# A change to a kernel

A Trainium2 kernel in raw Bass. Each change is traced through the code before it is run; then its result is given, and at the end why.

## The kernel

This version passes the check below. Parts that the changes do not touch are left out, as marked.

~~~python
from contextlib import ExitStack
import concourse.bass as bass
from concourse import mybir
F32 = mybir.dt.float32
BF16 = mybir.dt.bfloat16
U32 = mybir.dt.uint32
ALU = mybir.AluOpType
ACT = mybir.ActivationFunctionType
AX = mybir.AxisListType
ds = bass.ds
P = 128
B = 8
T = 512
N = B * T
NT = N // P
NCH = 2
NS = 16
KC = 4
PAD = KC - 1
RANK = 8
UNITS = 2 * B
XW = T + PAD
# ... lines 23 to 36 left out
SLOT_TILES = -(-SLOTS // P)
# ... lines 38 to 42 left out
HEADS, DK = 16, 8
# ... lines 44 to 53 left out
def setup_stage(nc, x, slots, pack1, W, xT, mod, convW, negA, sel, identb):
    w = lambda name: W[:, OFF1[name][0]:OFF1[name][1]]
    with ExitStack() as ctx:
        sb = lambda name, shape, dt=F32: ctx.enter_context(nc.sbuf_tensor(name, shape, dt))
        sem = lambda name: ctx.enter_context(nc.semaphore(name))
# ... lines 59 to 69 left out
        with nc.Block() as block:
            @block.sync
            def _(sp):
                sp.dma_start(W[:, :], pack1).then_inc(w_loaded, 16)
# ... lines 74 to 82 left out
                        last = nc.tensor.transpose(xps[i % 2][:, k * P:(k + 1) * P], xtok[:, 4 * i + k, :], w("ident"))
# ... lines 84 to 93 left out
            def _(act):
                act.wait_ge(w_loaded, 16)
                nc.scalar.activation(silu_c[:, :], W[:, OFF1["c0"][0]:OFF1["c1"][1]], ACT.Silu).then_inc(silu_ready, 1)
                nc.scalar.activation(negA[:, :], w("a_log"), ACT.Exp).then_inc(prepared, 1)
                act.wait_ge(prepared, 1)
                nc.scalar.mul(negA[:, :], negA[:, :], -1.0).then_inc(prepared, 1)
                nc.scalar.copy(identb[:, :], w("ident")).then_inc(prepared, 1)
            @block.vector
            def _(dve):
                for i in range(NT // 4):
                    dve.wait_ge(xps_ready, i + 1)
                    nc.vector.tensor_copy(xT[:, i * 4 * P:(i + 1) * 4 * P], xps[i % 2][:, :]).then_inc(xT_ready, 1)
# ... lines 106 to 109 left out
                for layer in range(2):
                    nc.vector.tensor_scalar(scales[:, layer, :, 1, :], scales[:, layer, :, 1, :], 1.0, None, ALU.add).then_inc(mod_step, 1)
                    gate = scales[:, layer, :, 2, :]
                    nc.vector.tensor_scalar(gsign[:, layer], gate, 0.0, 2.0, ALU.is_ge, ALU.mult).then_inc(mod_step, 1)
                    nc.vector.scalar_tensor_tensor(gabs[:, layer], gate, -1.0, gate, ALU.mult, ALU.max).then_inc(mod_step, 1)
# ... lines 115 to 117 left out
                    nc.vector.scalar_tensor_tensor(gate, gsign[:, layer], -1.0, gabs[:, layer], ALU.add, ALU.mult).then_inc(mod_step, 1)
            @block.gpsimd
            def _(pool):
# ... lines 121 to 124 left out
                for k in range(KC):
                    nc.gpsimd.tensor_tensor(convW[:, k, :], W[:, OFF1["m_in"][0]:OFF1["m_in"][0] + NCH * P],
                                            w("conv_w")[:, k * NCH * P:(k + 1) * NCH * P], ALU.mult).then_inc(conv_step, 1)
                nc.gpsimd.tensor_copy(sel[:, :, :], w("pick")[0:96, :].unsqueeze(2).to_broadcast([96, 32, P])).then_inc(conv_step, 1)
                pool.wait_ge(zeroed, 16)
def layernorm_stage(nc, tag, W, xT, hT, scale, shift):
    center = W[:, OFF1["center"][0]:OFF1["center"][1]]
    mean = W[:, OFF1["mean"][0]:OFF1["mean"][1]]
    eps = W[:, OFF1["eps"][0]:OFF1["eps"][1]]
    with ExitStack() as ctx:
        sb = lambda name: [ctx.enter_context(nc.sbuf_tensor(f"{tag}_{name}{i}", [P, T], F32)) for i in range(2)]
        ps = lambda name: [ctx.enter_context(nc.psum_tensor(f"{tag}_{name}{i}", [P, T], F32)) for i in range(2)]
        sem = lambda name: ctx.enter_context(nc.semaphore(f"{tag}_{name}"))
        sq, sd, rs, xn = sb("sq"), sb("sd"), sb("rs"), sb("xn")
        xc, var = ps("xc"), ps("var")
        xc_ready, sq_ready, var_ready, sd_ready = sem("xc_ready"), sem("sq_ready"), sem("var_ready"), sem("sd_ready")
        rs_ready, xn_ready, h_ready = sem("rs_ready"), sem("xn_ready"), sem("h_ready")
        with nc.Block() as block:
            @block.tensor
            def _(pe):
                with pe.Fori(0, B // 2) as i:
                    for u in range(2):
                        pe.wait_ge(xn_ready, 2 * i + u + 1)
                        nc.tensor.matmul(xc[u][:, :], center, xT[:, ds((2 * i + u) * T, T)], start=True, stop=True).then_inc(xc_ready, 1)
# ... lines 149 to 152 left out
            def _(act):
                act.sem_inc(h_ready, 2)
                with act.Fori(0, B // 2) as i:
# ... lines 156 to 162 left out
                    for u in range(2):
                        act.wait_ge(xn_ready, 2 * i + u + 3)
                        nc.scalar.activation(hT[:, ds((2 * i + u) * T, T)], xn[u][:, :], ACT.Identity,
                                             bias=shift(2 * i + u), scale=scale(2 * i + u)).then_inc(h_ready, 1)
            @block.vector
            def _(dve):
                dve.sem_inc(xn_ready, 2)
                with dve.Fori(0, B // 2) as i:
                    for u in range(2):
                        dve.wait_ge(sd_ready, 2 * i + u + 1)
                        dve.wait_ge(xn_ready, 2 * i + u + 1)
                        nc.vector.reciprocal(rs[u][:, :], sd[u][:, :]).then_inc(rs_ready, 1)
                        dve.wait_ge(rs_ready, 2 * i + u + 1)
                        dve.wait_ge(h_ready, 2 * i + u + 1)
                        nc.vector.tensor_tensor(xn[u][:, :], xc[u][:, :], rs[u][:, :], ALU.mult).then_inc(xn_ready, 1)
def mamba_inputs_stage(nc, W, hT, XP):
    w = lambda name: W[:, OFF1[name][0]:OFF1[name][1]]
    with ExitStack() as ctx:
        ps = [ctx.enter_context(nc.psum_tensor(f"xp_ps{i}", [P, T], F32)) for i in range(4)]
        sem = lambda name: ctx.enter_context(nc.semaphore(name))
        xp_ps_ready, xp_done, pad_done = sem("xp_ps_ready"), sem("xp_done"), sem("pad_done")
        with nc.Block() as block:
            @block.tensor
            def _(pe):
                with pe.Fori(0, B // 2) as i:
                    for k in range(4):
                        pe.wait_ge(xp_done, 4 * i + k + 1)
                        nc.tensor.matmul(ps[k][:, :], w("w_in")[:, (k % 2) * P:(k % 2 + 1) * P],
                                         hT[:, ds((2 * i + k // 2) * T, T)], start=True, stop=True).then_inc(xp_ps_ready, 1)
            @block.scalar
            def _(act):
                act.sem_inc(xp_done, 4)
                with act.Fori(0, B // 2) as i:
# ... lines 196 to 207 stand in the diff
        ps = lambda name: ctx.enter_context(nc.psum_tensor(name, [P, T], F32))
        sem = lambda name: ctx.enter_context(nc.semaphore(name))
        pre = sb("pre", [P, 4 * T])
        UZ = [sb(f"UZ{i}", [P, 4 * T]) for i in range(2)]
        xd = sb("xd", [P, T])
        ST = [sb(f"ST{i}", [96, T], BF16) for i in range(2)]
        r1 = sb("r1", [96, T])
        m1 = sb("m1", [96, T], BF16)
        xdt = sb("xdt", [P, NCH * T])
# ... lines 217 to 233 stand in the diff
        mult_done, scan_done, dt_ready, du_ready, fin_step, fin_done = (
# ... lines 235 to 257 stand in the diff
                    last = nc.tensor.matmul(pp[0:104, :], w("xproj")[:, c * 104:(c + 1) * 104], chunk(UZ[pv], c), start=c == 0, stop=c == NCH - 1)
            else:
                last = nc.tensor.matmul(pp[:, :], w("dt_w")[96:104, (k - 6) * P:(k - 5) * P], xd[96:104, :], start=True, stop=True)
            last.then_inc(pp_ready, 1)
        def pe_spread(pe, g, s, p, first):
# ... lines 263 to 291 stand in the diff
                if k <= 2:
                    nc.scalar.activation(chunk(pre, k - 1), pp[:, :], ACT.Identity, bias=w("conv_b")[:, k - 1:k]).then_inc(pp_copied, 1)
                else:
                    nc.scalar.activation(chunk(pre, k - 1), pp[:, :], ACT.Identity).then_inc(pp_copied, 1)
            elif k == 5:
                if u is not None:
                    act.wait_ge(split_step, 3 * v)
                nc.scalar.copy(ST[pv][:, :], pp[0:96, :])
                nc.scalar.copy(xd[0:104, :], pp[0:104, :]).then_inc(pp_copied, 1)
            else:
                if u is not None:
# ... lines 303 to 339 stand in the diff
                                    psB[s % 2][:, :].unsqueeze(1).to_broadcast([P, NCH, T]), ALU.mult).then_inc(mult_done, 1)
            for c in range(NCH):
# ... lines 342 to 350 stand in the diff
            nc.vector.scalar_tensor_tensor(DT[pv][:, :], xdt[:, :], 0.0, ab[:, :], ALU.max, ALU.add).then_inc(dt_ready, 1)
# ... lines 352 to 358 stand in the diff
                    if j == NS:
                        dve.wait_ge(du_ready, u + 2)
# ... lines 361 to 384 stand in the diff
        def dve_split(dve, v, pv):
            dve.wait_ge(rest_ready, v + 1)
            nc.vector.tensor_copy(m1[:, :], r1[:, :]).then_inc(split_step, 1)
            dve.wait_ge(split_step, 3 * v + 1)
# ... lines 389 to 445 stand in the diff
                        dve_turn(dve, 2 * i + p, p, True)
                dve_turn(dve, UNITS - 2, 0, True)
# ... lines 448 to 462 stand in the diff
        gated = [ctx.enter_context(nc.sbuf_tensor(f"wo_gated{i}", [P, T], F32)) for i in range(2)]
        sem = lambda name: ctx.enter_context(nc.semaphore(name))
        wo_ready, gated_ready, res_done = sem("wo_ready"), sem("gated_ready"), sem("res_done")
        with nc.Block() as block:
            @block.tensor
            def _(pe):
                with pe.Fori(0, B // 2) as i:
# ... lines 470 to 477 stand in the diff
                with dve.Fori(0, B // 2) as i:
                    for u in range(2):
                        b = 2 * i + u
                        dve.wait_ge(wo_ready, b + 1)
                        dve.wait_ge(res_done, b + 1)
                        nc.vector.tensor_scalar(gated[u][:, :], ps[u][:, :], w("b_out"), gate(b), ALU.add, ALU.mult).then_inc(gated_ready, 1)
            @block.gpsimd
            def _(pool):
                pool.sem_inc(res_done, 2)
                with pool.Fori(0, B // 2) as i:
                    for u in range(2):
                        b = 2 * i + u
                        pool.wait_ge(gated_ready, b + 3)
                        nc.gpsimd.tensor_tensor(xT[:, ds(b * T, T)], xT[:, ds(b * T, T)], gated[u][:, :], ALU.add).then_inc(res_done, 1)
def route_stage(nc, W, W2, pack2, hT, slots, cw, gather_at):
    w = lambda name: W2[:, OFF2[name][0]:OFF2[name][1]]
    with ExitStack() as ctx:
        sb = lambda name, shape, dt=F32: ctx.enter_context(nc.sbuf_tensor(name, shape, dt))
        sem = lambda name: ctx.enter_context(nc.semaphore(name))
        htok = sb("htok", [P, NT, P])
        big = lambda name: sb(name, [P, NT, E0])
        col = lambda name: sb(name, [P, NT])
        lm, ex, sc, key, oh, pos = big("lm"), big("ex"), big("scs"), big("key"), big("oh"), big("pos")
# ... lines 501 to 511 left out
        with nc.Block() as block:
# ... lines 513 to 516 left out
            def _(pe):
# ... lines 518 to 521 left out
                for i in range(NT // 4):
                    if i >= 2:
                        pe.wait_ge(htok_ready, i - 1)
                    for k in range(4):
                        t = 4 * i + k
                        last = nc.tensor.transpose(tps[i % 2][:, k, :], hT[:, t * P:(t + 1) * P], W[:, 0:P])
# ... lines 528 to 533 left out
            def _(act):
                for i in range(NT // 4):
                    act.wait_ge(tps_ready, i + 1)
                    nc.scalar.copy(htok[:, 4 * i:4 * i + 4, :], tps[i % 2][:, :, :]).then_inc(htok_ready, 1)
                act.wait_ge(lm_ready, 1)
                nc.scalar.activation(ex[:, :, :], lm[:, :, :], ACT.Exp).then_inc(ex_ready, 1)
            @block.vector
            def _(dve):
# ... lines 542 to 553 left out
                then(v.tensor_tensor(sc[:, :, :], ex[:, :, :], wide(sm), ALU.mult))
                then(v.tensor_reduce(top[:, :], sc[:, :, :], AX.X, ALU.max))
                then(v.tensor_tensor(key[:, :, :], sc[:, :, :], wide(top), ALU.is_ge))
                then(v.tensor_tensor(key[:, :, :], key[:, :, :], w("ramp").unsqueeze(1).to_broadcast([P, NT, E0]), ALU.mult))
# ... lines 558 to 561 left out
                then(v.tensor_tensor_scan(incl[:, :, :].rearrange("p e t -> p (e t)"), w("not_first"),
                                          tot[:, :, :].rearrange("p e t -> p (e t)"), 0.0, ALU.mult, ALU.add))
                then(v.tensor_tensor(incl[:, :, :], incl[:, :, :], tot[:, :, :], ALU.subtract))
                then(v.tensor_tensor(pos[:, :, :], psP[:, :, :], incl[:, :, :].rearrange("p e t -> p t e"), ALU.add))
                then(v.tensor_tensor(pos[:, :, :], pos[:, :, :], oh[:, :, :], ALU.mult))
                then(v.tensor_reduce(rank[:, :], pos[:, :, :], AX.X, ALU.add))
                then(v.tensor_scalar(ok[:, :], rank[:, :], float(CAP), None, ALU.is_le))
                then(v.tensor_tensor(cw[:, :], top[:, :], ok[:, :], ALU.mult))
                then(v.tensor_scalar(slot[:, :], m8[:, :], float(-CAP), float(E0 * CAP - 1), ALU.mult, ALU.add))
# ... lines 571 to 585 left out
def experts_stage(nc, W, W2, slots, results, w1, b1, w2):
# ... lines 587 to 589 left out
    with ExitStack() as ctx:
        sb = lambda name, shape, dt=F32: ctx.enter_context(nc.sbuf_tensor(name, shape, dt))
        sem = lambda name: ctx.enter_context(nc.semaphore(name))
# ... lines 593 to 609 left out
        src = slots[0:SLOT_TILES * P, :].rearrange("(n p) d -> p n d", p=P)
        with nc.Block() as block:
            @block.sync
            def _(sp):
                for i in range(4):
                    sp.dma_start(stok[:, cuts[i]:cuts[i + 1], :], src[:, cuts[i]:cuts[i + 1], :]).then_inc(s_loaded[i], 16)
                with sp.Fori(0, E0 // 2) as i:
                    for q in range(2):
                        e = 2 * i + q
                        sp.wait_ge(O_ready, RT * e + RT)
                        sp.dma_start(W1R[q][:, :], w1[ds(e * P, P), :]).then_inc(w_loaded[q], 16)
                        sp.dma_start(B1R[q][:, :], b1[ds(e * P, P), :]).then_inc(w_loaded[q], 16)
                        sp.dma_start(W2R[q][:, :, :], w2[ds(e * F0, F0), :].rearrange("(c p) d -> p c d", p=P)).then_inc(w_loaded[q], 16)
            @block.tensor
            def _(pe):
                pe.sem_inc(O_ready, 2 * RT)
                pe.sem_inc(H_ready, 8)
                for g, tiles in enumerate(groups):
                    if tiles[0] in cuts:
                        pe.wait_ge(s_loaded[cuts.index(tiles[0])], 16)
                    if g >= 2:
                        pe.wait_ge(sT_ready, g - 1)
                    for k, t in enumerate(tiles):
                        if t in cuts:
                            pe.wait_ge(s_loaded[cuts.index(t)], 16)
# ... lines 635 to 637 left out
                with pe.Fori(0, E0 // 2) as i:
                    for q in range(2):
                        pe.wait_ge(w_loaded[q], 48 * i + 48)
                        for n, (at, wide) in enumerate(parts):
                            for f in range(NF):
                                k = 16 * i + 8 * q + 4 * n + f
                                pe.wait_ge(hs_ready, k + 1)
                                nc.tensor.matmul(psH[f][:, 0:wide], W1R[q][:, f * P:(f + 1) * P],
                                                 sT[:, ds((2 * i + q) * CAP + at, wide)], start=True, stop=True).then_inc(H_ready, 1)
# ... lines 647 to 656 left out
            def _(act):
                act.sem_inc(hs_ready, 4)
# ... lines 659 to 667 left out
            def _(dve):
# ... lines 669 to 672 left out
                dve.sem_inc(yt_ready, 2)
                with dve.Fori(0, E0 // 2) as i:
                    for q in range(2):
                        for r in range(RT):
                            rows = min(ROWS, CAP - r * ROWS)
                            dve.wait_ge(O_ready, RT * (2 * i + q) + r + 1 + 2 * RT)
                            nc.vector.tensor_tensor(yt[0:rows, ds(((2 * i + q) * RT + r) * P, P)], psO[r % 2][0:rows, :],
                                                    w("b2")[0:rows, ds((2 * i + q) * P, P)], ALU.add).then_inc(yt_ready, 1)
            @block.gpsimd
            def _(pool):
                with pool.Fori(0, E0 // 2) as i:
                    for q in range(2):
                        pool.wait_ge(yt_ready, RT * (2 * i + q + 1) + 2)
                        full = (RT - 1) * ROWS
                        pool.dma_start(results[ds((2 * i + q) * CAP, full), :].rearrange("(r p) d -> p r d", p=ROWS),
                                       yt[0:ROWS, ds((2 * i + q) * RT * P, (RT - 1) * P)].rearrange("p (r d) -> p r d", d=P)).then_inc(stored, 16)
                        pool.dma_start(results[ds((2 * i + q) * CAP + full, CAP - full), :],
                                       yt[0:CAP - full, ds(((2 * i + q) * RT + RT - 1) * P, P)]).then_inc(stored, 16)
                pool.wait_ge(stored, 32 * E0)
def combine_stage(nc, W, results, cw, gather_at, xT, gate):
    with ExitStack() as ctx:
        sb = lambda name, shape, dt=F32: ctx.enter_context(nc.sbuf_tensor(name, shape, dt))
        sem = lambda name: ctx.enter_context(nc.semaphore(name))
        gtok, scaled = sb("gtok", [P, NT, P]), sb("scaled", [P, NT, P])
        ps = [ctx.enter_context(nc.psum_tensor(f"gps{i}", [P, 4 * P], F32)) for i in range(2)]
        gathered = [sem(f"gathered{i}") for i in range(NT // 4)]
        scaled_ready, ps_ready, res_done = sem("scaled_ready"), sem("gps_ready"), sem("g_res_done")
        with nc.Block() as block:
# ... lines 701 to 706 left out
            def _(act):
                for t in range(NT):
                    if t % 4 == 0:
                        act.wait_ge(gathered[t // 4], 64)
                    nc.scalar.activation(scaled[:, t, :], gtok[:, t, :], ACT.Copy, scale=cw[:, t:t + 1]).then_inc(scaled_ready, 1)
# ... lines 712 to 721 left out
            def _(dve):
                for i in range(NT // 4):
                    dve.wait_ge(ps_ready, i + 1)
                    x = xT[:, i * T:(i + 1) * T]
                    nc.vector.scalar_tensor_tensor(x, ps[i % 2][:, :], gate(i), x, ALU.mult, ALU.add).then_inc(res_done, 1)
def attention_stage(nc, W, pack3, scratch, m_scratch, hT, xT, identb, gate):
    w = lambda name: W3[:, OFF3[name][0]:OFF3[name][1]]
    ident = W[:, 0:P]
# ... lines 730 to 734 left out
    with ExitStack() as ctx:
        sb = lambda name, shape, dt=F32: ctx.enter_context(nc.sbuf_tensor("a_" + name, shape, dt))
        ps = lambda name: ctx.enter_context(nc.psum_tensor("a_" + name, [P, T], F32))
        sem = lambda name: ctx.enter_context(nc.semaphore("a_" + name))
# ... lines 739 to 766 left out
        def groups(half):
            first = half * HEADS // 2
            return [(j, first + h, n) for j, n in ((0, 4), (1, 2), (2, 1), (3, 1)) for h in range(0, HEADS // 2, n)]
        NG = len(groups(0))
# ... lines 771 to 836 left out
        def pe_values(pe, t, p, k):
            pe.wait_ge(E_done, UNITS_T * t + 5 * k + 5)
            if k == 0:
                pe.wait_ge(mb_used, 9 if isinstance(t, int) and t == 0 else v_used(t))
# ... lines 841 to 930 left out
        def dve_maxima(dve, n0, t1, half, a, b):
            for g, (j, h0, nh) in enumerate(groups(half)[a:b]):
# ... lines 933 to 935 left out
                src = psM[(half * NG + a + g) % 2][:, 0:nh * (j + 1) * P].rearrange("p (h k) -> p h k", h=nh)
                nc.vector.tensor_reduce(MX[:, j, h0:h0 + nh], src, AX.X, ALU.max).then_inc(M_used, 1)
            if b == NG:
# ... lines 939 to 942 left out
                v.tensor_scalar(NR[:, :, :], MX[:, :, hs], -1.0, None, ALU.mult).then_inc(m_step, 1)
# ... lines 944 to 951 left out
        def dve_use(dve, name, n, t, t2, p1):
            dve.wait_ge(mb_ready, n + 1)
            v = nc.vector
            if name[0] in "qk":
# ... lines 956 to 960 left out
                v.tensor_tensor((TB if swap else TA)[:, :], mb[:, :], w("sin" if swap else "cos"), ALU.mult).then_inc(mb_used, 1)
            elif name == "V":
                v.tensor_copy(VA[p1][:, :, :, 0:DK], mb[:, :].rearrange("p (i h r) -> p i h r", i=QT, r=DK)).then_inc(mb_used, 1)
            elif name[0] == "G":
# ... lines 965 to 968 left out
                v.tensor_tensor(OTK[:, :, 32 * g:32 * g + 32].rearrange("p j (c r) -> p j c r", c=4), o[:, :, :, 0:DK],
                                rec[:, :, :].unsqueeze(3).to_broadcast([P, QT, 4, DK]), ALU.mult).then_inc(mb_used, 1)
# ... lines 971 to 978 left out
            else:
                x = xT[:, ds(t * T, T)]
                v.scalar_tensor_tensor(x, mb[:, :], gate(t), x, ALU.mult, ALU.add).then_inc(mb_used, 1)
        def dve_turn(dve, c):
# ... lines 983 to 993 left out
            for name in TAIL:
                use(name)
                if name == "G3":
                    dve.sem_inc(x_done, 1)
        def pool_rope(pool, b, pb, x, used, used_prev):
            q, at = parts[x][pb], 6 * b + 3 * x
            pool.wait_ge(mb_used, used)
# ... lines 1001 to 1020 left out
        def send_maxima(sp, b, half, used, pb):
            sp.wait_ge(mb_used, used)
# ... lines 1023 to 1027 left out
        with nc.Block() as block:
# ... lines 1029 to 1069 left out
            def _(act):
                act.wait_ge(loaded, 16)
                nc.scalar.copy(mqk[:, :], w("mask_qk")).then_inc(act_init, 1)
                nc.scalar.copy(mkq[:, :], w("mask_kq")).then_inc(act_init, 1)
                nc.scalar.copy(HB[:, :], hT[:, 0:T]).then_inc(hb_ready, 1)
# ... lines 1075 to 1107 left out
def group_route_stage(nc, W4, pack4, hT, identb, spread, cT):
    w = lambda name: W4[:, OFF4[name][0]:OFF4[name][1]]
    with ExitStack() as ctx:
        sb = lambda name, shape, dt=F32: ctx.enter_context(nc.sbuf_tensor("g_" + name, shape, dt))
        sem = lambda name: ctx.enter_context(nc.semaphore("g_" + name))
# ... lines 1113 to 1124 left out
        STEPS = 51
        with nc.Block() as block:
# ... lines 1127 to 1130 left out
            def _(pe):
# ... lines 1132 to 1135 left out
                pe.wait_ge(step, STEPS)
# ... lines 1137 to 1144 left out
            def _(act):
                act.wait_ge(loaded, 16)
                nc.scalar.copy(spread[:, :], w("spread")[0:48, :]).then_inc(spread_ready, 1)
                act.wait_ge(logits_ready, 1)
                nc.scalar.activation(scores[:, :, :], psL[:, :, :], ACT.Sigmoid).then_inc(scores_ready, 1)
                for i in range(NT // 4):
                    act.wait_ge(cps_ready, i + 1)
                    nc.scalar.copy(cT[:, i * T:(i + 1) * T], cps[i % 2][:, :]).then_inc(cT_ready, 1)
# ... lines 1153 to 1207 left out
def group_experts_stage(nc, W4, hT, spread, cT, xT, gate):
    w = lambda name: W4[:, OFF4[name][0]:OFF4[name][1]]
    with ExitStack() as ctx:
        sb = lambda name, n: [ctx.enter_context(nc.sbuf_tensor(f"f_{name}{i}", [P, T], F32)) for i in range(n)]
        ps = lambda name, n: [ctx.enter_context(nc.psum_tensor(f"f_{name}{i}", [P, T], F32)) for i in range(n)]
        sem = lambda name: ctx.enter_context(nc.semaphore("f_" + name))
        SG, HU, HC = sb("SG", 2), sb("HU", 2), sb("HC", 3)
        psG, psU, psC, psY = ps("psG", 2), ps("psU", 2), ps("psC", 2), ps("psY", 2)
        G_ready, U_ready, C_ready, D_done, SG_ready, HU_ready, HC_ready, x_done = (
            sem(n) for n in ("G_ready", "U_ready", "C_ready", "D_done", "SG_ready", "HU_ready", "HC_ready", "x_done"))
        LAG = 2
        with nc.Block() as block:
            @block.tensor
            def _(pe):
                pe.sem_inc(D_done, 3)
                with pe.Fori(0, B // 2) as i:
                    for q in range(2):
                        b = 2 * i + q
                        h = hT[:, ds(b * T, T)]
                        for c in range(FC + LAG):
# ... lines 1228 to 1235 left out
                            if c < RC:
                                nc.tensor.matmul(psC[c % 2][:, :], spread[:, c * P:(c + 1) * P], cT[:, ds(b * T, T)], start=True, stop=True).then_inc(C_ready, 1)
                            d = c - LAG
                            if d >= 0:
# ... lines 1240 to 1242 left out
                                nc.tensor.matmul(psY[q][:, :], w("down_w")[:, d * P:(d + 1) * P], HC[(FC * q + d) % 3][:, :],
                                                 start=d == 0, stop=d == FC - 1).then_inc(D_done, 1)
            @block.scalar
            def _(act):
                act.sem_inc(SG_ready, 2)
# ... lines 1248 to 1255 left out
            def _(dve):
                dve.sem_inc(HU_ready, 2)
                dve.sem_inc(HC_ready, 2)
                dve.sem_inc(x_done, 2)
                with dve.Fori(0, B // 2) as i:
                    for q in range(2):
                        b = 2 * i + q
                        for c in range(FC):
# ... lines 1264 to 1267 left out
                            nc.vector.tensor_tensor(HU[r][:, :], SG[r][:, :], psU[r][:, :], ALU.mult).then_inc(HU_ready, 1)
                            dve.wait_ge(HU_ready, n + 3)
                            dve.wait_ge(D_done, n + 1)
                            if c < RC:
                                dve.wait_ge(C_ready, RC * b + c + 1)
                                nc.vector.tensor_tensor(HC[(FC * q + c) % 3][:, :], HU[r][:, :], psC[c % 2][:, :], ALU.mult).then_inc(HC_ready, 1)
# ... lines 1274 to 1276 left out
                        x = xT[:, ds(b * T, T)]
                        nc.vector.scalar_tensor_tensor(x, psY[q][:, :], gate(b), x, ALU.mult, ALU.add).then_inc(x_done, 1)
def output_stage(nc, W, xT, out):
    w = lambda name: W[:, OFF1[name][0]:OFF1[name][1]]
    with ExitStack() as ctx:
        ps = [ctx.enter_context(nc.psum_tensor(f"out_ps{i}", [P, 4 * P], F32)) for i in range(2)]
        tok = ctx.enter_context(nc.sbuf_tensor("out_tok", [P, NT, P], F32))
        sem = lambda name: ctx.enter_context(nc.semaphore(name))
        out_ps_ready, tok_ready, stored = sem("out_ps_ready"), sem("tok_ready"), sem("stored")
        o = out.rearrange("(n p) d -> p n d", p=P)
        with nc.Block() as block:
            @block.tensor
            def _(pe):
                for i in range(NT // 4):
                    if i >= 2:
                        pe.wait_ge(tok_ready, i - 1)
                    for k in range(4):
                        t = 4 * i + k
                        last = nc.tensor.transpose(ps[i % 2][:, k * P:(k + 1) * P], xT[:, t * P:(t + 1) * P], w("ident"))
                    last.then_inc(out_ps_ready, 1)
            @block.vector
            def _(dve):
                for i in range(NT // 4):
                    dve.wait_ge(out_ps_ready, i + 1)
                    nc.vector.tensor_copy(tok[:, 4 * i:4 * i + 4, :], ps[i % 2][:, :].rearrange("p (k d) -> p k d", k=4)).then_inc(tok_ready, 1)
            @block.sync
            def _(sp):
                for i in range(NT // 4):
                    sp.wait_ge(tok_ready, i + 1)
                    sp.dma_start(o[:, 4 * i:4 * i + 4, :], tok[:, 4 * i:4 * i + 4, :]).then_inc(stored, 16)
                sp.wait_ge(stored, 16 * (NT // 4))
def program(nc, ins, out):
    with ExitStack() as ctx:
        sb = lambda name, shape, dt=F32: ctx.enter_context(nc.sbuf_tensor(name, shape, dt))
        W = sb("W", [P, WIDTH1])
        xT = sb("xT", [P, N])
        mod = sb("mod", [P, 2, 6, B])
        modv = lambda layer, j: (lambda b: mod[:, layer, j, :][:, ds(b, 1)])
        identb = sb("identb", [P, P], BF16)
        with ExitStack() as mamba:
            msb = lambda name, shape, dt=F32: mamba.enter_context(nc.sbuf_tensor(name, shape, dt))
# ... lines 1318 to 1331 stand in the diff
            W2, cw, gather_at = msb("W2", [P, WIDTH2]), msb("cw", [P, NT]), msb("gather_at", [P, NT], U32)
            with nc.sbuf_tensor("hT1", [P, N], F32) as hT:
                layernorm_stage(nc, "ln1", W, xT, hT, modv(0, 4), modv(0, 3))
                route_stage(nc, W, W2, ins["pack2"], hT, slots, cw, gather_at)
            experts_stage(nc, W, W2, slots, results, ins["w1"], ins["b1"], ins["w2"])
            combine_stage(nc, W, results, cw, gather_at, xT, modv(0, 5))
        with nc.sbuf_tensor("hT2", [P, N], F32) as hT:
            layernorm_stage(nc, "ln2", W, xT, hT, modv(1, 1), modv(1, 0))
            attention_stage(nc, W, ins["pack3"], ins["scratch"], ins["m_scratch"], hT, xT, identb, modv(1, 2))
        with ExitStack() as ffn:
            fsb = lambda name, shape, dt=F32: ffn.enter_context(nc.sbuf_tensor(name, shape, dt))
            W4, hT = fsb("W4", [P, WIDTH4]), fsb("hT3", [P, N])
            spread, cT = fsb("spread", [48, RC * P], BF16), fsb("cT", [48, N], BF16)
            layernorm_stage(nc, "ln3", W, xT, hT, modv(1, 4), modv(1, 3))
            group_route_stage(nc, W4, ins["pack4"], hT, identb, spread, cT)
            group_experts_stage(nc, W4, hT, spread, cT, xT, modv(1, 5))
        output_stage(nc, W, xT, out)
def kernel(**inputs):
    import numpy as np
    import concourse.bacc as bacc
    from concourse.bass_utils import run_bass_kernel_spmd
    a = {k: np.asarray(v) for k, v in inputs.items()}
    f = np.float32
    halves = lambda m: np.ascontiguousarray(m.reshape(2, P, -1).transpose(1, 0, 2).reshape(P, -1))
    eye = np.eye(P, dtype=f)
    part = {}
    part["ident"], part["center"] = eye, eye - f(1 / P)
# ... lines 1359 to 1364 left out
    part["conv_b"], part["m_in"] = halves(m["conv_b"]), m["m_in_w"].T
    part["conv_w"] = np.broadcast_to(m["conv_w"][:, 0, :].T.reshape(1, -1), (P, KC * NCH * P))
    xp = m["xproj_w"]
    part["xproj"] = halves(np.concatenate([xp[RANK:]] * 3 + [xp[:RANK]], 0).T)
    dtw = np.zeros((P, NCH * P), f)
    dtw[96:96 + RANK] = m["dt_w"].T
    part["dt_w"], part["dt_b"] = dtw, halves(m["dt_b"])
    part["a_log"], part["d_skip"] = halves(m["A_log"]), halves(m["Dp"])
    part["m_out"], part["w_out"], part["b_out"] = halves(m["m_out_w"].T), m["w_out"].T, m["b_out"][:, None]
# ... lines 1374 to 1397 left out
    part["before"] = np.broadcast_to(np.tril(np.ones((GROUPS, GROUPS), f), -1).reshape(-1), (P, GROUPS * GROUPS))
# ... lines 1399 to 1412 left out
    ins["slots"] = nc.dram_tensor("slots", (SLOT_TILES * P + N, P), F32).ap()
# ... lines 1414 to 1420 left out
~~~

## The check

Each version is built for the chip and then run in the instruction-level simulator with its race detector on. The run must end, and the outputs must be finite and agree with the reference within bounds. A version can fail by a data race, a semaphore race, a deadlock, NaN or inf, wrong values, a read of memory that it has not written, or a refusal by the build. The simulator fills memory that was never written with NaN and refuses most reads of bytes that still belong to an earlier tile.

## Change 1, to the kernel above

~~~diff
--- before.py
+++ after.py
@@ -196,12 +196,12 @@
                     for k in range(4):
                         act.wait_ge(xp_ps_ready, 4 * i + k + 1)
                         src = ps[k][:, :] if k % 2 == 0 else ps[k][:, ::-1]
-                        nc.scalar.activation(XP[:, ds((4 * i + k) * XW + PAD, T)], src, ACT.Identity,
+                        nc.scalar.activation(XP[:, ds((4 * i + k + 1) * XW + PAD, T)], src, ACT.Identity,
                                              bias=w("b_in")[:, k % 2:k % 2 + 1]).then_inc(xp_done, 1)
             @block.gpsimd
             def _(pool):
                 nc.gpsimd.memset(XP[:, :].rearrange("p (u t) -> p u t", t=XW)[:, :, 0:PAD], 0.0).then_inc(pad_done, 1)
-def mamba_stage(nc, W, XP, convW, negA, sel, mo):
+def mamba_stage(nc, W, XP, convW, negA, sel):
     w = lambda name: W[:, OFF1[name][0]:OFF1[name][1]]
     with ExitStack() as ctx:
         sb = lambda name, shape, dt=F32: ctx.enter_context(nc.sbuf_tensor(name, shape, dt))
@@ -217,17 +217,16 @@
         ab = sb("ab", [P, NCH * T])
         DT = [sb(f"DT{i}", [P, NCH * T]) for i in range(2)]
         DU = [sb(f"DU{i}", [P, NCH * T]) for i in range(2)]
-        CS = [sb(f"CS{i}", [P, T]) for i in range(2)]
+        CS = [sb(f"CS{i}", [P, T]) for i in range(4)]
+        DA = [sb(f"DA{i}", [P, NCH * T]) for i in range(4)]
         DB = [sb(f"DB{i}", [P, NCH * T]) for i in range(2)]
-        H = [sb(f"H{i}", [P, T]) for i in range(4)]
-        PR = [sb(f"PR{i}", [P, T]) for i in range(4)]
-        TT = sb("TT", [P, NCH * T])
+        H = [sb(f"H{i}", [P, T]) for i in range(8)]
+        PR = [sb(f"PR{i}", [P, T]) for i in range(8)]
         YZ = sb("YZ", [P, NCH * T])
         psB = [ps("psB0"), ps("psB1")]
-        psC = ps("psC")
-        psD = [ps("psD0"), ps("psD1")]
+        psC = [ps("psC0"), ps("psC1")]
         psY = [ps("psY0"), ps("psY1")]
-        pp = ps("pp")
+        banks = [ps("pp0"), ps("pp1")]
         B_ready, C_ready, Y_done, pp_ready = sem("B_ready"), sem("C_ready"), sem("Y_done"), sem("pp_ready")
         pp_copied, silu_done, softplus_step, cs_ready, dA_ready = (
             sem("pp_copied"), sem("silu_done"), sem("softplus_step"), sem("cs_ready"), sem("dA_ready"))
@@ -235,23 +234,25 @@
             sem("mult_done"), sem("scan_done"), sem("dt_ready"), sem("du_ready"), sem("fin_step"), sem("fin_done"))
         prod_ready, rest_ready, split_step = sem("prod_ready"), sem("rest_ready"), sem("split_step")
         chunk = lambda t, c: t[:, c * T:(c + 1) * T]
-        used = lambda u, k: 8 * u + 7 + k
-        SLOT = {3: 0, 4: 1, 5: 2, 6: 3, 7: 4, 10: 5, 11: 6, 12: 7}
+        ORDER = (1, 2, 0, 3, 4, 5, 6, 7)
+        place = lambda u, k: 0 if isinstance(u, int) and u == UNITS - 1 else ORDER.index(k)
+        used = lambda u, k: 8 * u + 7 + place(u, k)
+        bank = lambda u, k: banks[(k - 1 if u is None else 7 + place(u, k)) % 2]
+        STEPS = {3: (1, 2), 5: (0,), 6: (3,), 7: (4,), 10: (5,), 11: (6,), 12: (7,)}
         def pe_step(pe, k, u, v, pv):
-            if k or u is not None:
-                before = used(u, k) if u is not None else k - 1
-                if u is not None or k > 1:
-                    pe.wait_ge(pp_copied, before)
+            pp = bank(u, k)
+            if u is not None or k > 2:
+                pe.wait_ge(pp_copied, (used(u, k) if u is not None else k - 1) - 1)
             if k == 0:
                 pe.wait_ge(fin_done, u + 1)
                 for c in range(NCH):
                     last = nc.tensor.matmul(pp[:, :], w("m_out")[:, c * P:(c + 1) * P], chunk(YZ, c), start=c == 0, stop=c == NCH - 1)
             elif k in (1, 2):
                 for tap in range(KC):
-                    last = nc.tensor.matmul(pp[:, :], convW[:, tap, (k - 1) * P:k * P], XP[:, ds(v * XW + tap, T)],
+                    last = nc.tensor.matmul(pp[:, :], convW[:, tap, (k - 1) * P:k * P], XP[:, ds((v + 1) * XW + tap, T)],
                                             start=tap == 0, stop=tap == KC - 1)
             elif k in (3, 4):
-                last = nc.tensor.matmul(pp[:, :], w("m_in")[:, (k - 1) * P:k * P], XP[:, ds(v * XW + PAD, T)], start=True, stop=True)
+                last = nc.tensor.matmul(pp[:, :], w("m_in")[:, (k - 1) * P:k * P], XP[:, ds((v + 1) * XW + PAD, T)], start=True, stop=True)
             elif k == 5:
                 pe.wait_ge(silu_done, v + 1)
                 for c in range(NCH):
@@ -263,29 +264,32 @@
             if not first or s >= 2:
                 pe.wait_ge(mult_done, g - 1)
             nc.tensor.matmul(psB[s % 2][:, :], sel[:, s, :], ST[p][:, :], start=True, stop=True).then_inc(B_ready, 1)
-            if not first or s >= 1:
-                pe.wait_ge(cs_ready, g)
-            nc.tensor.matmul(psC[:, :], sel[:, NS + s, :], ST[p][:, :], start=True, stop=True).then_inc(C_ready, 1)
+            if not first or s >= 2:
+                pe.wait_ge(cs_ready, g - 1)
+            nc.tensor.matmul(psC[s % 2][:, :], sel[:, NS + s, :], ST[p][:, :], start=True, stop=True).then_inc(C_ready, 1)
         def pe_turn(pe, u, p, more):
-            for j in range(2, NS + 2):
+            for j in range(3, NS + 3):
                 if j < NS:
                     pe_spread(pe, 16 * u + j, j, p, False)
                 elif more:
                     if j == NS:
                         pe.wait_ge(split_step, 3 * u + 6)
                     pe_spread(pe, 16 * u + j, j - NS, 1 - p, False)
-                if j in SLOT and (more or SLOT[j] == 0):
-                    pe_step(pe, SLOT[j], u, u + 1, 1 - p)
+                for k in STEPS.get(j, ()):
+                    if more or k == 0:
+                        pe_step(pe, k, u, u + 1, 1 - p)
                 for c in range(NCH):
-                    pe.wait_ge(prod_ready, 32 * u + 2 * (j - 2) + c + 1)
-                    if j == 2:
-                        pe.wait_ge(fin_done, u + 1)
-                    nc.tensor.matmul(psY[c][:, :], w("ident"), PR[(2 * (j - 2) + c) % 4][:, :],
-                                     start=j == 2, stop=j == NS + 1).then_inc(Y_done, 1)
+                    n = 2 * (j - 3) + c
+                    pe.wait_ge(prod_ready, 32 * u + n + 9)
+                    if j == 3:
+                        pe.wait_ge(fin_step, 2 * u + c + 1)
+                    nc.tensor.matmul(psY[c][:, :], w("ident"), PR[n % 8][:, :],
+                                     start=j == 3, stop=j == NS + 2).then_inc(Y_done, 1)
         def act_step(act, k, u, v, pv):
+            pp = bank(u, k)
             act.wait_ge(pp_ready, used(u, k) + 1 if u is not None else k)
             if k == 0:
-                nc.scalar.copy(mo[:, ds(u * T, T)], pp[:, ::-1] if pv else pp[:, :]).then_inc(pp_copied, 1)
+                nc.scalar.copy(XP[:, ds(u * XW + PAD, T)], pp[:, ::-1] if pv else pp[:, :]).then_inc(pp_copied, 1)
             elif k <= 4:
                 if u is not None:
                     act.wait_ge(silu_done, v)
@@ -303,37 +307,43 @@
                     act.wait_ge(dt_ready, v)
                 nc.scalar.activation(chunk(xdt, k - 6), pp[:, :], ACT.Identity, bias=w("dt_b")[:, k - 6:k - 5]).then_inc(pp_copied, 1)
             if k == 4:
-                act.wait_ge(pp_copied, used(u, 5) if u is not None else 4)
+                act.wait_ge(pp_copied, used(u, 4) + 1 if u is not None else 4)
                 if u is not None:
                     act.wait_ge(fin_done, u + 1)
                 nc.scalar.activation(UZ[pv][:, :], pre[:, :], ACT.Silu).then_inc(silu_done, 1)
             if k == 7:
-                act.wait_ge(pp_copied, used(u, 8) if u is not None else 7)
+                act.wait_ge(pp_copied, used(u, 7) + 1 if u is not None else 7)
                 nc.scalar.activation(ab[:, :], xdt[:, :], ACT.Abs).then_inc(softplus_step, 1)
                 act.wait_ge(softplus_step, 3 * v + 1)
                 nc.scalar.activation(ab[:, :], ab[:, :], ACT.Exp, scale=-1.0).then_inc(softplus_step, 1)
                 act.wait_ge(softplus_step, 3 * v + 2)
                 nc.scalar.activation(ab[:, :], ab[:, :], ACT.Ln, bias=1.0).then_inc(softplus_step, 1)
         def act_turn(act, u, p, more):
-            for j in range(2, NS + 2):
-                if j - 1 in SLOT and (more or SLOT[j - 1] == 0):
-                    act_step(act, SLOT[j - 1], u, u + 1, 1 - p)
-                if j < NS:
-                    act_state_at(act, 16 * u + j, j, p)
+            for j in range(3, NS + 3):
+                for k in STEPS.get(j - 1, ()):
+                    if more or k == 0:
+                        act_step(act, k, u, u + 1, 1 - p)
+                if j < NS or more:
+                    act_c(act, 16 * u + j, j % NS, False)
+                if j + 1 < NS:
+                    act_da(act, 16 * u + j + 1, j + 1, p, False)
                 elif more:
-                    if j == NS:
+                    if j + 1 == NS:
                         act.wait_ge(dt_ready, u + 2)
-                    act_state_at(act, 16 * u + j, j - NS, 1 - p)
-        def act_state_at(act, g, s, p):
+                    act_da(act, 16 * u + j + 1, j + 1 - NS, 1 - p, False)
+        def act_c(act, g, s, first):
             act.wait_ge(C_ready, g + 1)
-            act.wait_ge(prod_ready, 2 * g - 2)
-            nc.scalar.copy(CS[s % 2][:, :], psC[:, :]).then_inc(cs_ready, 1)
+            if not first:
+                act.wait_ge(prod_ready, 2 * g + 2)
+            nc.scalar.copy(CS[s % 4][:, :], psC[s % 2][:, :]).then_inc(cs_ready, 1)
+        def act_da(act, g, s, p, first):
             for c in range(NCH):
-                act.wait_ge(scan_done, 2 * g - 1 + c)
-                nc.scalar.activation(psD[c][:, :], chunk(DT[p], c), ACT.Exp, scale=negA[:, c * NS + s:c * NS + s + 1]).then_inc(dA_ready, 1)
+                if not first:
+                    act.wait_ge(scan_done, 2 * g + c - 7)
+                nc.scalar.activation(chunk(DA[s % 4], c), chunk(DT[p], c), ACT.Exp, scale=negA[:, c * NS + s:c * NS + s + 1]).then_inc(dA_ready, 1)
         def dve_state(dve, g, s, p, first):
             dve.wait_ge(B_ready, g + 1)
-            if not first:
+            if not first or s >= 2:
                 dve.wait_ge(scan_done, 2 * g - 2)
             nc.vector.tensor_tensor(DB[s % 2][:, :].rearrange("p (c t) -> p c t", c=NCH),
                                     DU[p][:, :].rearrange("p (c t) -> p c t", c=NCH),
@@ -342,9 +352,8 @@
                 dve.wait_ge(dA_ready, 2 * g + c + 1)
                 if c == 0:
                     dve.wait_ge(mult_done, g + 1)
-                if not first:
-                    dve.wait_ge(prod_ready, 2 * g + c - 3)
-                nc.vector.tensor_tensor_scan(H[(2 * s + c) % 4][:, :], psD[c][:, :], chunk(DB[s % 2], c), 0.0,
+                dve.wait_ge(prod_ready, 2 * g + c + 1)
+                nc.vector.tensor_tensor_scan(H[(2 * s + c) % 8][:, :], chunk(DA[s % 4], c), chunk(DB[s % 2], c), 0.0,
                                              ALU.mult, ALU.add).then_inc(scan_done, 1)
         def dve_dt(dve, v, pv):
             dve.wait_ge(softplus_step, 3 * v + 3)
@@ -352,7 +361,7 @@
             dve.wait_ge(dt_ready, v + 1)
             nc.vector.tensor_tensor(DU[pv][:, :], DT[pv][:, :], UZ[pv][:, 0:NCH * T], ALU.mult).then_inc(du_ready, 1)
         def dve_turn(dve, u, p, more):
-            for j in range(2, NS + 2):
+            for j in range(3, NS + 3):
                 if j < NS:
                     dve_state(dve, 16 * u + j, j, p, False)
                 elif more:
@@ -361,24 +370,23 @@
                     dve_state(dve, 16 * u + j, j - NS, 1 - p, False)
                 if j == 12 and more:
                     dve_split(dve, u + 1, 1 - p)
-                if j == 14 and more:
+                if j == 13 and more:
                     dve_dt(dve, u + 1, 1 - p)
-            dve.wait_ge(Y_done, 32 * u + 32)
+            dve.wait_ge(Y_done, 32 * u + 40)
             dve.wait_ge(pp_ready, used(u, 0) + 1)
             for c in range(NCH):
-                nc.vector.scalar_tensor_tensor(chunk(TT, c), chunk(UZ[p], c), w("d_skip")[:, c:c + 1], psY[c][:, :],
+                nc.vector.scalar_tensor_tensor(chunk(YZ, c), chunk(UZ[p], c), w("d_skip")[:, c:c + 1], psY[c][:, :],
                                                ALU.mult, ALU.add).then_inc(fin_step, 1)
-            dve.wait_ge(fin_step, 2 * u + 2)
-            nc.vector.tensor_tensor(YZ[:, :], TT[:, :], UZ[p][:, NCH * T:], ALU.mult).then_inc(fin_done, 1)
-        def pool_state(pool, g, s, first):
+            dve.wait_ge(fin_step, 2 * u + 4)
+            nc.vector.tensor_tensor(YZ[:, :], YZ[:, :], UZ[p][:, NCH * T:], ALU.mult).then_inc(fin_done, 1)
+        def pool_state(pool, g, s):
             for c in range(NCH):
                 n = 2 * g + c
                 pool.wait_ge(scan_done, n + 1)
                 if c == 0:
                     pool.wait_ge(cs_ready, g + 1)
-                if not first:
-                    pool.wait_ge(Y_done, n - 3)
-                nc.gpsimd.tensor_tensor(PR[(2 * s + c) % 4][:, :], H[(2 * s + c) % 4][:, :], CS[s % 2][:, :], ALU.mult).then_inc(prod_ready, 1)
+                pool.wait_ge(Y_done, n + 1)
+                nc.gpsimd.tensor_tensor(PR[(2 * s + c) % 8][:, :], H[(2 * s + c) % 8][:, :], CS[s % 4][:, :], ALU.mult).then_inc(prod_ready, 1)
         def pool_split_rest(pool, v, pv, copied):
             pool.wait_ge(pp_copied, copied)
             nc.gpsimd.tensor_tensor(r1[:, :], xd[0:96, :], ST[pv][:, :], ALU.subtract).then_inc(rest_ready, 1)
@@ -389,57 +397,56 @@
             nc.vector.tensor_copy(ST[pv][32:64, :], m1[32:64, :]).then_inc(split_step, 1)
             nc.vector.tensor_tensor(ST[pv][64:96, :], r1[64:96, :], m1[64:96, :], ALU.subtract).then_inc(split_step, 1)
         def pool_turn(pool, u, p, more):
-            for j in range(2, NS + 2):
+            for j in range(3, NS + 3):
                 if j < NS:
-                    pool_state(pool, 16 * u + j, j, False)
+                    pool_state(pool, 16 * u + j, j)
                 elif more:
-                    pool_state(pool, 16 * u + j, j - NS, False)
+                    pool_state(pool, 16 * u + j, j - NS)
                 if j == 11 and more:
                     pool_split_rest(pool, u + 1, 1 - p, used(u, 5) + 1)
         with nc.Block() as block:
             @block.tensor
             def _(pe):
+                pe.sem_inc(Y_done, 8)
                 for k in range(1, 8):
                     pe_step(pe, k, None, 0, 0)
                 pe.wait_ge(split_step, 3)
-                for s in range(2):
+                for s in range(3):
                     pe_spread(pe, s, s, 0, True)
                 with pe.Fori(0, B - 1) as i:
                     for p in range(2):
                         pe_turn(pe, 2 * i + p, p, True)
                 pe_turn(pe, UNITS - 2, 0, True)
                 pe_turn(pe, UNITS - 1, 1, False)
-                pe.wait_ge(pp_copied, used(UNITS - 1, 1))
+                pe.wait_ge(pp_copied, used(UNITS - 1, 0))
                 pe.wait_ge(fin_done, UNITS + 1)
                 for c in range(NCH):
-                    last = nc.tensor.matmul(pp[:, :], w("m_out")[:, c * P:(c + 1) * P], chunk(YZ, c), start=c == 0, stop=c == NCH - 1)
+                    last = nc.tensor.matmul(banks[0][:, :], w("m_out")[:, c * P:(c + 1) * P], chunk(YZ, c), start=c == 0, stop=c == NCH - 1)
                 last.then_inc(pp_ready, 1)
             @block.scalar
             def _(act):
                 for k in range(1, 8):
                     act_step(act, k, None, 0, 0)
                 act.wait_ge(dt_ready, 1)
-                for s in range(2):
-                    act.wait_ge(C_ready, s + 1)
-                    nc.scalar.copy(CS[s][:, :], psC[:, :]).then_inc(cs_ready, 1)
-                    for c in range(NCH):
-                        if s:
-                            act.wait_ge(scan_done, c + 1)
-                        nc.scalar.activation(psD[c][:, :], chunk(DT[0], c), ACT.Exp, scale=negA[:, c * NS + s:c * NS + s + 1]).then_inc(dA_ready, 1)
+                for s in range(4):
+                    act_da(act, s, s, 0, True)
+                    if s < 3:
+                        act_c(act, s, s, True)
                 with act.Fori(0, B - 1) as i:
                     for p in range(2):
                         act_turn(act, 2 * i + p, p, True)
                 act_turn(act, UNITS - 2, 0, True)
                 act_turn(act, UNITS - 1, 1, False)
-                act.wait_ge(pp_ready, used(UNITS - 1, 1) + 1)
-                nc.scalar.copy(mo[:, UNITS * T:(UNITS + 1) * T], pp[:, ::-1]).then_inc(pp_copied, 1)
+                act.wait_ge(pp_ready, used(UNITS - 1, 0) + 2)
+                nc.scalar.copy(XP[:, UNITS * XW + PAD:UNITS * XW + PAD + T], banks[0][:, ::-1]).then_inc(pp_copied, 1)
             @block.vector
             def _(dve):
+                dve.sem_inc(fin_step, 2)
                 nc.vector.memset(YZ[:, :], 0.0).then_inc(fin_done, 1)
                 dve_split(dve, 0, 0)
                 dve_dt(dve, 0, 0)
                 dve.wait_ge(du_ready, 1)
-                for s in range(2):
+                for s in range(3):
                     dve_state(dve, s, s, 0, True)
                 with dve.Fori(0, B - 1) as i:
                     for p in range(2):
@@ -448,15 +455,16 @@
                 dve_turn(dve, UNITS - 1, 1, False)
             @block.gpsimd
             def _(pool):
+                pool.sem_inc(prod_ready, 8)
                 pool_split_rest(pool, 0, 0, 5)
-                for s in range(2):
-                    pool_state(pool, s, s, True)
+                for s in range(3):
+                    pool_state(pool, s, s)
                 with pool.Fori(0, B - 1) as i:
                     for p in range(2):
                         pool_turn(pool, 2 * i + p, p, True)
                 pool_turn(pool, UNITS - 2, 0, True)
                 pool_turn(pool, UNITS - 1, 1, False)
-def mamba_outputs_stage(nc, W, mo, xT, gate):
+def mamba_outputs_stage(nc, W, XP, xT, gate):
     w = lambda name: W[:, OFF1[name][0]:OFF1[name][1]]
     with ExitStack() as ctx:
         ps = [ctx.enter_context(nc.psum_tensor(f"wo_ps{i}", [P, T], F32)) for i in range(2)]
@@ -470,8 +478,8 @@
                     for u in range(2):
                         b = 2 * i + u
                         pe.wait_ge(gated_ready, b + 1)
-                        nc.tensor.matmul(ps[u][:, :], w("w_out"), mo[:, ds((2 * b + 1) * T, T)], start=True, stop=False)
-                        nc.tensor.matmul(ps[u][:, :], w("w_out"), mo[:, ds((2 * b + 2) * T, T)], start=False, stop=True).then_inc(wo_ready, 1)
+                        nc.tensor.matmul(ps[u][:, :], w("w_out"), XP[:, ds((2 * b + 1) * XW + PAD, T)], start=True, stop=False)
+                        nc.tensor.matmul(ps[u][:, :], w("w_out"), XP[:, ds((2 * b + 2) * XW + PAD, T)], start=False, stop=True).then_inc(wo_ready, 1)
             @block.vector
             def _(dve):
                 dve.sem_inc(gated_ready, 2)
@@ -1318,14 +1326,13 @@
             convW = msb("convW", [P, KC, NCH * P])
             negA = msb("negA", [P, NCH * NS])
             sel = msb("sel", [96, 32, P], BF16)
-            XP = msb("XP", [P, UNITS * XW])
+            XP = msb("XP", [P, (UNITS + 1) * XW])
             setup_stage(nc, ins["x"], ins["slots"], ins["pack1"], W, xT, mod, convW, negA, sel, identb)
             with nc.sbuf_tensor("hT0", [P, N], F32) as hT:
                 layernorm_stage(nc, "ln0", W, xT, hT, modv(0, 1), modv(0, 0))
                 mamba_inputs_stage(nc, W, hT, XP)
-            with nc.sbuf_tensor("mo", [P, (UNITS + 1) * T], F32) as mo:
-                mamba_stage(nc, W, XP, convW, negA, sel, mo)
-                mamba_outputs_stage(nc, W, mo, xT, modv(0, 2))
+            mamba_stage(nc, W, XP, convW, negA, sel)
+            mamba_outputs_stage(nc, W, XP, xT, modv(0, 2))
         slots, results = ins["slots"], ins["results"]
         with ExitStack() as moe:
             msb = lambda name, shape, dt=F32: moe.enter_context(nc.sbuf_tensor(name, shape, dt))
~~~

### Trace

1. The hunks in order, without judgement.
 - Input stage: the write moves to XP slot `4 * i + k + 1`. `mamba_stage` loses `mo`.
 - Buffers: CS goes from 2 to 4, DA is new in SBUF (4), H and PR go from 4 to 8, TT is gone. PSUM: psC becomes two banks, psD goes, `pp` becomes `banks` (two).
 - Step bookkeeping: `ORDER`, `place`, `used`, `bank`, `STEPS`; the wait at the head of `pe_step` is rewritten.
 - Spread and turns: psC[s % 2] with `cs_ready, g - 1`; j runs 3..18; Y matmuls wait on `prod_ready` and `fin_step`.
 - ACT: step 0 writes XP; `act_state_at` splits into `act_c` and `act_da`.
 - Drivers: Y_done and prod_ready are preset to 8 and fin_step to 2; the prologue does three states. The output stage reads XP; the program drops `mo` and enlarges XP.

2. Is there space? Bytes per partition added: CS 4096, DA 16384, H 8192, PR 8192, XP 515*4 = 2060, total 38924. Removed: mo 17*512*4 = 34816 and TT 4096, total 38912. Net growth in the mamba scope is 12 bytes. The absolute total cannot be formed, since WIDTH1 is not printed. PSUM holds psB 2, psC 2, psY 2 and pp 2: eight 2 KiB banks, exactly the count the Trainium skill's PSUM page gives.

3. Does XP survive double use? Slot u takes the output of unit u-1 during turn u, and unit u-1's input sits in the same slot. Its last readers are the `pe_step` k 1..4 matmuls of turn u-2 (or the prologue). Turn u reads slot u+2. ACT's write waits `pp_ready, used(u, k) + 1`, a later PE increment than those reads. Taps 0..3 read at most `tap + T` = 515 = XW, inside the slot. The pad memset covers 17 slots. Slot 0's data is written at turn 0 and never read. The outputs read slots 2b+1 and 2b+2, up to slot 16, which the final copy writes. No conflict here.

4. Do the ring counts hold? With global state g and product n = 2g+c:
 - The Pool waits `Y_done, n + 1`; with the preset 8, n = 8 needs 9, so Y matmul 0 is done before PR[0] is reused.
 - The scan waits `prod_ready, 2 * g + c + 1`; at n = 8 that is 9, so product 0 has read H[0].
 - `act_da` at g = 4, c = 0 waits `scan_done` 1, so scan 0 has read DA[0]. 
 - `act_c` at g = 4 waits `prod_ready` 10, so products 0 and 1 have read CS[0].
 - DB at g = 2 waits `scan_done` 2, which covers both scans of state 0.
 - Y at u = 0, j = 3, c = 0 waits `prod_ready` 9: product 0. The last one, u = 15, j = 18, c = 1, is n = 31 and waits 520 = 8 + 512 products.
 - `fin_step, 2 * u + c + 1` at u = 1, c = 0 asks 3: preset 2 plus the first psY read of turn 0. The in-place YZ waits `fin_step, 2 * u + 4`, both chunks written. 
 All of these agree with their presets.

5. Does the alternation of the two pp banks hold? Prologue uses k = 1..7 are indices 0..6 in banks 0,1,0,1,0,1,0. Turn 0 starts at index 7, `(7 + 0) % 2` = bank 1. Step order 1, 2, 0, 3..7 matches `STEPS`. Index n waits `pp_copied` ≥ n - 1, so index n-2, the previous user of that bank, has been copied out. At the end, `used(15, 0)` = 127 is in bank 1, and index 128 uses bank 0 after `pp_copied` 127. As bank reuse this is right.

6. What else did the old wait carry? Removed: `before = used(u, k) if u is not None else k - 1`, meaning every earlier copy had finished. Replaced by `(used(u, k) if u is not None else k - 1) - 1`. A step that reads the copied result of the step just before it loses its order unless another wait stands.
 - k = 5 reads UZ: `pe.wait_ge(silu_done, v + 1)` stands, and SiLU itself waits for k = 4's copy. Closed.
 - k = 0 reads YZ: `fin_done, u + 1` stands. Closed.
 - k = 1..4 read XP and weights from before this block, or slots not being written. Closed.
 - k = 6 and 7 read `xd[96:104, :]` under the `else:`, where the printed branch holds no wait of its own. ACT writes xd in step 5: `nc.scalar.copy(xd[0:104, :], pp[0:104, :]).then_inc(pp_copied, 1)`.

7. Prologue with numbers. For k = 6 PE waits `pp_copied` ≥ (6 - 1) - 1 = 4. The xd copy is the fifth increment. PE's k = 5 had already waited `silu_done` 1, which follows ACT's own wait for `pp_copied` 4, so the wait for 4 is already met. PE goes on to read xd directly behind its k = 5 matmuls. ACT's step 5 starts only once `pp_ready` reaches 5, set by the last k = 5 matmul, and then does the ST copy before the xd copy. Nothing makes PE wait for that copy; the old count 5 did. For k = 7 the count is 5, so k = 7 is ordered.

8. Could a steady-state turn close it? k = 6 issues at PE j = 11 with `used` = 8u+13 and waits 8u+12; the xd copy is increment 8u+13. The spread at j = 11 asks `cs_ready` ≥ 16u+10, i.e. `act_c` of j = 9. ACT's step 5 comes at its j = 11, after `act_c` of j = 10. Y matmuls at j = 10 wait `prod_ready` 32u+24, which is state 16u+7. `mult_done` 16u+10 is the DVE's state j = 9. None implies the xd copy, so every turn that prepares a next unit repeats the hole.

9. What shows first? xd is written by ACT and read by PE with no semaphore between. The Trainium skill's overview says engines run in parallel and are ordered only by semaphores. In the prologue the read starts before the write and sees whatever xd's bytes held. Those bytes may be unwritten or stale, depending on placement, which is not printed in full. That makes an unwritten-memory finding possible, but the unordered pair exists on every schedule.

10. The rings, banks and XP reuse are sound. The certain fault is the weakened `pp_copied` wait at k = 6, met already in the prologue. The forecast is a data race on xd between PE and ACT; a stale or uninitialised read of xd is the next most likely report.

Verdict before the run: it fails with a data race (chance of passing: 4 in 100).

### Result

The version failed with a data race.

~~~text
RaceCondition: Single-core race (core 0)
WRITE(xd) without proper synchronization with prior op READ(xd) which is PE instruction #89, but this WRITE is only synchronized with PE instructions through #88.
Prior Instruction I-466 :  PE Matmult wait:S[pp_copied]>=4 out=[dt.float32@pp1_set:[[512, 128], [1, 512]]] in=[dt.float32@xd_set+49152:[[512, 8], [1, 512]], dt.float32@W_set+450373:[[4650, 8], [1, 128]]] start_tensor_calc=True stop_tensor_calc=True tile_size=(32, 128) tile_position=(96, 0)  update:S[pp_ready]++1
Current Instruction I-1408 : ACT TensorCopy out=[dt.float32@xd_set:[[512, 104], [1, 512]]] in=[dt.float32@pp0_set:[[512, 104], [1, 512]]]  update:S[pp_copied]++1
~~~

## Trying a fix

Steps 6 and 7 found it: PE #89 is the k = 6 matmul, waiting `pp_copied` >= 4, and ACT's I-1408 is the `xd` copy giving increment 5. The repair must restore that count for k = 6 alone, keeping the banks' alternation.

~~~diff
--- before.py
+++ after.py
@@ -259,4 +259,6 @@
                     last = nc.tensor.matmul(pp[0:104, :], w("xproj")[:, c * 104:(c + 1) * 104], chunk(UZ[pv], c), start=c == 0, stop=c == NCH - 1)
             else:
+                if k == 6:
+                    pe.wait_ge(pp_copied, used(u, k) if u is not None else k - 1)
                 last = nc.tensor.matmul(pp[:, :], w("dt_w")[96:104, (k - 6) * P:(k - 5) * P], xd[96:104, :], start=True, stop=True)
             last.then_inc(pp_ready, 1)
~~~

k = 6 now waits for 5 in the prologue and 8u+13 in a turn, the increment of the `xd` copy; k = 7 already has that count. No deadlock should follow: ACT's step 5 needs only PE's step 5, issued earlier, and older splits. Space is unchanged. The rings and presets recount cleanly, so the remaining risk is a fault in later code or left-out lines that this early stop hid. Chance of passing: 88 in 100.

The patched version passed the check.

The run confirms that the wait at k = 6 cures the race and that the presets and ring counts hold together in the simulator; the patched version was not run on a chip. It takes back one step of the loosened wait, a lead that this step's data never allowed. "ACT's step 5 needs only PE's step 5" names its direct waits: ACT must also finish its j = 10 work, which waits on DVE and Pool.

## Why change 1 failed

One `pp_copied` count served two purposes. Reuse of a bank needs the copy of step n-2, but a step that multiplies what ACT copied out of step n-1 needs that newer copy. Before the change `before` was the count of all earlier copies, so it protected the data as well as the single `pp`. A chip is exposed too: the Trainium skill's architecture overview says that engines run in parallel and synchronize only through semaphores, so dt can come out wrong.

The trace in hindsight. The forecast was right, and steps 6 and 7 decided it. Step 9 says flatly "In the prologue the read starts before the write"; the message does list the read as the prior operation, but the code fixes no order, so that was likely and not certain. Step 8's `cs_ready` ≥ 16u+10 and 8u+12 against 8u+13 recount correctly; its claim for later turns was not run on its own, since the patched version guards both places. The result settles step 9's doubt over which report comes first: the race, not unwritten memory. Step 10's finding on rings, banks and XP reuse agrees with the pass of the patched version, though no run tested those hunks alone. Step 2's byte counts recount correctly from printed sizes.

To carry over. When a wait on a count is loosened, as here where a single PSUM bank became two, check each step behind it for other data that the same count also guarded and that no other wait orders, here xd between steps 5 and 6.
